# A change to a kernel

A Trainium2 kernel in raw Bass. Each change is traced through the code before it is run; then its result is given, and at the end why.

## The inputs

From the reference program:

~~~python
kernel_name = 'mk_seq_preln_d1_jaxref_r8_cb44a8'
~~~

The reference program's inputs, by name, type and shape:

~~~text
L0_attn_x: float32 [4, 1024, 128]
L0_attn_Wq: float32 [128, 128]
L0_attn_bq: float32 [128]
L0_attn_Wk: float32 [128, 128]
L0_attn_bk: float32 [128]
L0_attn_Wv: float32 [128, 128]
L0_attn_bv: float32 [128]
L0_attn_Wo: float32 [128, 128]
L0_attn_bo: float32 [128]
L0_attn_m: float32 [16]
L0_ffn_router_w: float32 [16, 128]
L0_ffn_gate_up_proj: float32 [16, 128, 256]
L0_ffn_down_proj: float32 [16, 128, 128]
L0_ffn_shared_gate_w: float32 [512, 128]
L0_ffn_shared_up_w: float32 [512, 128]
L0_ffn_shared_down_w: float32 [128, 512]
~~~

## The kernel

This version passes the check below. Parts that the changes do not touch are left out, as marked.

~~~python
from contextlib import ExitStack
import numpy as np
import concourse.bass as bass
from concourse import mybir
ALU = mybir.AluOpType
ACT = mybir.ActivationFunctionType
AX = mybir.AxisListType
F32 = mybir.dt.float32
F32R = mybir.dt.float32r
I32 = mybir.dt.int32
P = 128
def build_block(nc, x, Wq, bq, Wk, bk, Wv, bv, Wo, bo, m, router_w, gate_up, down, shared_gate, shared_up,
                shared_down, out):
    B, S, D = x.shape
    HEADS = m.shape[0]
    HD = D // HEADS
    E, _, F2 = gate_up.shape
    F = F2 // 2
    SF = shared_gate.shape[0]
    T = B * S
    NT = T // P
    TB = S // P
    Q = 4
# ... lines 24 to 47 stand in the diff
        def sb(name, shape, dt=F32):
            return ctx.enter_context(nc.sbuf_tensor(name, shape, dt))
        def sem(name):
            return ctx.enter_context(nc.semaphore(name))
        xres = sb("xres", [P, NT, D])
        h_rows = sb("h_rows", [P, NT, W])
        hT = sb("hT", [P, 2, T], F32R)
# ... lines 55 to 62 left out
        ident = sb("ident", [P, P])
        before = sb("before", [P, P])
        ones = sb("ones", [P, P])
        eps_col = sb("eps_col", [P, 1])
        zero_col = sb("zero_col", [P, 1])
        rwT = sb("rwT", [P, 2, E], F32R)
        sgT = sb("sgT", [P, 2, SF], F32R)
# ... lines 70 to 76 stand in the diff
        yT = sb("yT", [P, 512])
        top = sb("top", [P, NT])
# ... lines 79 to 96 stand in the diff
        ktop = [sb(f"ktop{i}", [P, n]) for i, n in enumerate(sizes)]
# ... lines 98 to 104 stand in the diff
            w_raw = sb_a("w_raw", [P, 2, EC, F2])
            qkv = sb_a("qkv", [P, QRING, Q, QKV])
            sq = sb_a("sq", [P, Q, 2 * D])
            xT = sb_a("xT", [P, 2, Q * P])
            hT_raw = sb_a("hT_raw", [P, 2, Q * P])
            qT = sb_a("qT", [P, RING, Q * P])
            ss = sb_a("ss", [P, 2, Q, 2 * HEADS])
            rn = sb_a("rn", [P, 2, Q, 2 * HEADS])
            vkm = sb_a("vkm", [P, 2, D])
            wb = sb_a("wb", [P, 2, D])
            w_qkv = sb_a("w_qkv", [P, QKV])
            b_qkv = sb_a("b_qkv", [P, QKV])
            center = sb_a("center", [P, P])
# ... lines 118 to 123 stand in the diff
            sg_in = sb_a("sg_in", [P, KC, D])
# ... lines 125 to 143 stand in the diff
        ld_wd, ld_m = sem("ld_wd"), sem("ld_m")
# ... lines 145 to 151 stand in the diff
        var1, std1, rstd1 = sem("var1"), sem("std1"), sem("rstd1")
        center_rdy, wc_mm, wc_rdy, bo_add = sem("center_rdy"), sem("wc_mm"), sem("wc_rdy"), sem("bo_add")
        xT_mm, xT_sb = sem("xT_mm"), sem("xT_sb")
        qkv_mm, qkv_sb, sq_done, ss_done = sem("qkv_mm"), sem("qkv_sb"), sem("sq_done"), sem("ss_done")
        ssum, nrm, rn_rdy = sem("ssum"), sem("nrm"), sem("rn_rdy")
        v_rdy, q_rdy = sem("v_rdy"), sem("q_rdy")
        vk_mm, vkm_rdy, wb_mm, wb_rdy = sem("vk_mm"), sem("vkm_rdy"), sem("wb_mm"), sem("wb_rdy")
        qT_mm, qT_sb, y_mm, x1_rdy = sem("qT_mm"), sem("qT_sb"), sem("y_mm"), sem("x1_rdy")
# ... lines 160 to 182 stand in the diff
        STEPS = NQ + 3
        SPLIT_STEPS = (2, 4, 6, 8)
        def live(c):
            return 0 <= c < NQ
        def attended(s):
            return [c for c in range(NQ) if min(c + 3, NQ + 1) == s]
        def turned(s):
            return [c for c in range(NQ) if min(c + 4, NQ + 2) == s]
        turns = [("x", 0), ("x", 1)]
        for s in range(1, STEPS):
            turns += [("h", c) for c in turned(s)] + [("x", s + 1)] * live(s + 1)
# ... lines 194 to 215 stand in the diff
                sp.dma_start(xres[:, Q * c:Q * c + Q, :], x_rows[:, Q * c:Q * c + Q, :]).then_inc(ld_x[c], 16)
                if c == 0:
                    for n, b in enumerate((bq, bk, bv)):
                        sp.dma_start(b_qkv[:, D * n:D * n + D], b.partition_broadcast(P)).then_inc(ld_b, 16)
                if c == 1:
                    sp.dma_start(b_o[:], bo.partition_broadcast(P)).then_inc(ld_wo, 16)
                    sp.dma_start(w_o[:], Wo).then_inc(ld_wo, 16)
            sp.dma_start(sg_in[:], shared_gate.rearrange("(k f) h -> f k h", f=P)).then_inc(ld_ws, 16)
# ... lines 224 to 264 stand in the diff
            g.memset(eps_col[:], EPS)
            g.memset(zero_col[:], 0.0).then_inc(k_col, 1)
            g.memset(ident[:], 0.0)
            g.memset(before[:], 1.0)
            g.memset(ones[:], 1.0)
# ... lines 270 to 277 stand in the diff
                            pattern=[[1, P]], channel_multiplier=-1)
            g.affine_select(out=head_mask[:], in_=head_mask[:], compare_op=ALU.is_ge, fill=0.0, base=0,
                            pattern=[[-HD, HEADS], [0, HD]], channel_multiplier=1).then_inc(k_pool, 1)
# ... lines 281 to 293 stand in the diff
                            pattern=[[HD, HEADS], [0, HD]], channel_multiplier=-1).then_inc(k_pool, 1)
            def scale_heads(c, col, r_col, done):
                pool.wait_ge(rn_rdy, c + 1)
                v = qkv[:, c % QRING, :, col:col + D].rearrange("p j (n d) -> p j n d", d=HD)
                r = rn[:, c % 2, :, r_col:r_col + HEADS].unsqueeze(3).broadcast_to([P, Q, HEADS, HD])
                g.tensor_tensor(v, v, r, ALU.mult).then_inc(done, 1)
            def add_bo(c):
# ... lines 301 to 305 left out
                g.tensor_tensor(r, r, b_o[:].unsqueeze(1).broadcast_to([P, Q, D]), ALU.add).then_inc(bo_add, 1)
            def hT_lo(c):
                pool.wait_ge(hT_hi_rdy, c + 1)
                g.tensor_tensor(hT[:, 1, 512 * c:512 * c + 512], hT_raw[:, c % 2],
                                hT[:, 0, 512 * c:512 * c + 512].bitcast(F32), ALU.subtract).then_inc(hT_rdy, 1)
# ... lines 311 to 315 left out
            def scale_h(c):
                t = slice(Q * c, Q * c + Q)
                pool.wait_ge(score_rdy, 1)
                pool.wait_ge(xT_mm, turn_no["h", c])
                g.tensor_tensor(h_rows[:, t, 0:D], h_rows[:, t, 0:D], score[:, t].unsqueeze(2).broadcast_to([P, Q, D]),
                                ALU.mult).then_inc(hs_pool, 1)
            for s in range(STEPS):
# ... lines 323 to 327 left out
                if live(s - 1):
                    add_bo(s - 1)
                if s in SPLIT_STEPS:
# ... lines 331 to 338 stand in the diff
                    pool.wait_ge(hs_pool, t // Q + 1)
                else:
                    pool.wait_ge(hs_rdy, t - Q * POOL_QUADS + 1)
                if t >= 2:
# ... lines 343 to 361 stand in the diff
            act.dma_start(m_col[:], m.unsqueeze(1).broadcast_to([HEADS, HD])).then_inc(ld_m, 16)
            for dst, src in ((w_qkv[:, 0:D], Wq), (w_qkv[:, D:2 * D], Wk), (w_qkv[:, 2 * D:QKV], Wv)):
                act.dma_start(dst, src).then_inc(ld_wa, 16)
            act.wait_ge(xT_mm, turn_no["x", 0])
            a.copy(xT[:, 0], ps_xT[:]).then_inc(xT_sb, 1)
# ... lines 367 to 370 left out
            a.activation(m_tmp[:, 3:4], m_tmp[:, 2:3], ACT.Exp, bias=zero_col[:],
                         scale=-float(np.log(S))).then_inc(ach, 1)
# ... lines 373 to 376 left out
            def norm_h(c):
                act.wait_ge(rstd2, c + 1)
                for t in tiles(c):
                    last = a.activation(h_rows[:, t, 0:D], xres[:, t, :], ACT.Identity, bias=nm2[:, t:t + 1],
                                        scale=rs2[:, t:t + 1])
                last.then_inc(h_rdy, 1)
            def xT_copy(c):
# ... lines 384 to 386 left out
                a.copy(xT[:, c % 2], ps_xT[:]).then_inc(xT_sb, 1)
            def hT_hi(c):
# ... lines 389 to 391 left out
                a.copy(hT_raw[:, c % 2], ps_xT[:]).then_inc(xT_sb, 1)
                act.wait_ge(xT_sb, turn_no["h", c])
                a.copy(hT[:, 0, 512 * c:512 * c + 512], hT_raw[:, c % 2]).then_inc(hT_hi_rdy, 1)
# ... lines 395 to 424 left out
            def silu_shared(c, k):
                n = c * KC + k
                act.wait_ge(s_gu_mm, n + 1)
                a.activation(sg_act[:, k % 2], pair[:, 2 * (k % 2)], ACT.Silu).then_inc(s_silu, 1)
# ... lines 429 to 470 left out
            act.wait_ge(score_rdy, 2)
            act.wait_ge(xT_mm, 2 * NQ)
            for t in range(Q * POOL_QUADS, NT):
                row = h_rows[:, t, 0:D]
                a.activation(row, row, ACT.Copy, scale=score[:, t:t + 1]).then_inc(hs_rdy, 1)
            hi_shared(0, 2)
            silu_shared(0, 3)
            def yT_copy(c):
                act.wait_ge(s_dn_mm, (c + 1) * KC)
                a.copy(yT[:], ps_yT[:]).then_inc(yT_sb, 1)
            def shared(lo, hi):
                if lo > 0:
                    hi_shared(lo, 0)
                    for k in range(2, KC):
                        silu_shared(lo, k)
                        hi_shared(lo, k - 1)
                for c in range(lo + 1, hi):
                    silu_shared(c, 0)
                    hi_shared(c - 1, KC - 1)
                    silu_shared(c, 1)
                    hi_shared(c, 0)
                    yT_copy(c - 1)
                    for k in range(2, KC):
# ... lines 494 to 521 stand in the diff
            links = [0]
            def link(ins):
                links[0] += 1
                ins.then_inc(dch, 1)
                dve.wait_ge(dch, links[0])
            def stats(c, st, mv, done):
                for t in tiles(c):
                    last = v.bn_stats(st[:, t, :], xres[:, t, :])
                link(last)
                for t in tiles(c):
                    last = v.bn_aggr(mv[:, t, :], st[:, t, :])
                last.then_inc(done, 1)
# ... lines 534 to 540 left out
            def h_scales(c):
# ... lines 542 to 544 left out
                v.scalar_tensor_tensor(out=nm2[:, t], in0=mv2[:, t, 0], scalar=-1.0, in1=rs2[:, t], op0=ALU.mult,
                                       op1=ALU.mult).then_inc(rstd2, 1)
            def take_qkv(c):
# ... lines 548 to 553 left out
                for j, t in enumerate(tiles(c)):
                    if j % 2 == 0:
                        dve.wait_ge(qkv_mm, 2 * c + j // 2 + 1)
                    last = v.scalar_tensor_tensor(out=qkv[:, c % QRING, j, :], in0=pair[:, j, 0:QKV],
                                                  scalar=rs1[:, t:t + 1], in1=b_qkv[:], op0=ALU.mult, op1=ALU.add)
                    if j % 2:
                        last.then_inc(qkv_sb, 1)
# ... lines 561 to 588 left out
            def act_shared(c, k):
                dve.wait_ge(s_silu, c * KC + k + 1)
                if not (isinstance(c, int) and c == 0 and k < 2):
                    dve.wait_ge(s_spl_rdy, c * KC + k - 1)
                v.tensor_tensor(s_act[:, k % 2], pair[:, 2 * (k % 2) + 1], sg_act[:, k % 2], ALU.mult
                                ).then_inc(s_act_rdy, 1)
# ... lines 595 to 632 left out
            v.engine_nop().then_inc(y_free, 1)
            logits = ps_log[:].rearrange("p (t e) -> p t e", e=E)
            def choose(i):
                t, n = PARTS[i], sizes[i]
                dve.wait_ge(log_mm, t.stop // Q)
                v.tensor_reduce(top[:, t], logits[:, t, :], AX.X, ALU.max).then_inc(top_rdy, 1)
                dve.wait_ge(top_rdy, i + 1)
# ... lines 640 to 653 left out
            def place(i):
# ... lines 655 to 657 left out
                v.tensor_tensor(pos[:, PARTS[i]], first[:, PARTS[i]], ahead[:, PARTS[i]], ALU.add).then_inc(pos_rdy, 1)
            dve.wait_ge(k_pool, 2)
            choose(0)
            act_shared(0, 0)
            act_shared(0, 1)
            lo_shared(0, 0)
            count_ahead(0)
            lo_shared(0, 1)
            choose(1)
            v.tensor_tensor(cnt[:], cnt_part[:, 0], cnt_part[:, 1], ALU.add).then_inc(cnt_rdy, 1)
# ... lines 668 to 698 stand in the diff
                v.tensor_tensor(r, ps_y[:].rearrange("p (j d) -> p j d", d=D), r, ALU.add).then_inc(y_free, 1)
            def shared(lo, hi):
                if lo > 0:
                    lo_shared(lo, 0)
                    for k in range(2, KC):
                        act_shared(lo, k)
                        lo_shared(lo, k - 1)
                for c in range(lo + 1, hi):
                    act_shared(c, 0)
                    lo_shared(c - 1, KC - 1)
                    act_shared(c, 1)
                    lo_shared(c, 0)
                    act_shared(c, 2)
                    lo_shared(c, 1)
                    add_shared(c - 1)
# ... lines 714 to 749 stand in the diff
            pe.wait_ge(k_id, 1)
            def center_weights():
                pe.wait_ge(center_rdy, 1)
                pe.wait_ge(ld_wa, 16 * 3)
                te.matmul(pair[:, 0, 0:QKV], center[:], w_qkv[:], start=True, stop=True).then_inc(wc_mm, 1)
            def turn(src, kind, c):
                n = turn_no[kind, c]
# ... lines 757 to 762 left out
                for j, t in enumerate(tiles(c)):
                    last = te.transpose(ps_xT[:, P * j:P * j + P], src[:, t, 0:D], ident[:])
                last.then_inc(xT_mm, 1)
            def project(c):
# ... lines 767 to 769 left out
                for j in range(Q):
                    if j % 2 == 0 and c >= 1:
                        pe.wait_ge(qkv_sb, 2 * (c - 1) + j // 2 + 1)
                    last = te.matmul(pair[:, j, 0:QKV], xT[:, c % 2, P * j:P * j + P], w_c[:], start=True, stop=True)
                    if j % 2:
                        last.then_inc(qkv_mm, 1)
            def v_by_k(c):
# ... lines 777 to 780 left out
                for j in range(Q):
                    last = te.matmul(ps_vk[:, 0:D], qkv[:, c % QRING, j, 2 * D:QKV], qkv[:, c % QRING, j, D:2 * D],
                                     start=(h == 0 and j == 0), stop=(h == QB - 1 and j == Q - 1))
                last.then_inc(vk_mm, 1)
            def fold_wo(b):
# ... lines 786 to 788 left out
                te.matmul(ps_vk[:, D:2 * D], vkm[:, b % 2], w_o[:], start=True, stop=True).then_inc(wb_mm, 1)
            def turn_q(c):
# ... lines 791 to 795 left out
                for j in range(Q):
                    last = te.transpose(ps_qy[:, P * j:P * j + P], qkv[:, c % QRING, j, 0:D], ident[:])
                last.then_inc(qT_mm, 1)
            def attend(c):
# ... lines 800 to 803 left out
                for j in range(Q):
                    last = te.matmul(ps_qy[:, P * j:P * j + P], qT[:, c % RING, P * j:P * j + P], wb[:, c // QB % 2],
                                     start=True, stop=True)
                last.then_inc(y_mm, 1)
            def split_product(out, lhs, rhs):
                te.matmul(out, lhs[:, 0], rhs[:, 0], start=True, stop=False)
                te.matmul(out, lhs[:, 0], rhs[:, 1], start=False, stop=False)
                return te.matmul(out, lhs[:, 1], rhs[:, 0], start=False, stop=True)
            def route(c):
# ... lines 813 to 815 left out
                for t in tiles(c):
                    last = split_product(ps_log[:, E * t:E * t + E], hT[:, :, P * t:P * t + P], rwT)
                last.then_inc(log_mm, 1)
            def turn_weights(n):
# ... lines 820 to 823 left out
                if n == 3:
                    last = te.transpose(setup_bank[:, 0:E], rw_in[:], ident[0:E, 0:E])
                else:
                    for k in range(KC):
                        src = (sg_in[:, k, :], su_in[:, k, :], sd_in[:, P * k:P * k + P])[n]
                        last = te.transpose(setup_bank[:, P * k:P * k + P], src, ident[:])
                last.then_inc(su_mm, 1)
            def gate_up_shared(c, k):
                n = c * KC + k
                if not (isinstance(c, int) and n < 2):
                    pe.wait_ge(s_act_rdy, n - 1)
                h = hT[:, :, bass.ds(c * 512, 512)]
                split_product(pair[:, 2 * (k % 2)], sgT[:, :, P * k:P * k + P], h)
                split_product(pair[:, 2 * (k % 2) + 1], suT[:, :, P * k:P * k + P], h).then_inc(s_gu_mm, 1)
# ... lines 838 to 848 left out
            for s in range(STEPS):
# ... lines 850 to 855 left out
                if s == NQ + 1:
                    pe.wait_ge(qkv_sb, 2 * NQ)
# ... lines 858 to 880 left out
            pe.wait_ge(cnt_rdy, 1)
            te.matmul(ps_vk[:, 0:E], before[:], cnt[:], start=True, stop=True)
            te.matmul(ps_vk[:, 32:32 + E], ones[:], cnt[:], start=True, stop=True).then_inc(cnt_mm, 1)
            gate_up_shared(0, 3)
            down_shared(0, 1)
            def turn_y(c, first=False):
                pe.wait_ge(yT_sb, c + 1)
                pe.wait_ge(y_free, c + 1)
                for j in range(Q):
                    last = te.transpose(ps_y[:, P * j:P * j + P], yT[:, P * j:P * j + P], ident[:])
                last.then_inc(yT_mm, 1)
            def shared(lo, hi):
                if lo > 0:
                    for k in range(2, KC):
                        gate_up_shared(lo, k)
                        down_shared(lo, k - 2)
                for c in range(lo + 1, hi):
                    gate_up_shared(c, 0)
                    down_shared(c - 1, KC - 2)
                    gate_up_shared(c, 1)
                    down_shared(c - 1, KC - 1)
                    gate_up_shared(c, 2)
                    turn_y(c - 1)
# ... lines 904 to 962 stand in the diff
def kernel(**inputs):
    import concourse.bacc as bacc
    from concourse.bass_utils import run_bass_kernel_spmd
    nc = bacc.Bacc("TRN2", target_bir_lowering=False, num_devices=1)
    arrays = {name: np.ascontiguousarray(inputs[name]) for name in _INS}
    args = [nc.dram_tensor(name, a.shape, F32, kind="ExternalInput").ap() for name, a in arrays.items()]
    out = nc.dram_tensor("out", arrays["L0_attn_x"].shape, F32, kind="ExternalOutput").ap()
    build_block(nc, *args, out)
    return run_bass_kernel_spmd(nc, [arrays], core_ids=[0]).results[0]["out"]
~~~

## The check

Each version is built for the chip and then run in the instruction-level simulator with its race detector on. The run must end, and the outputs must be finite and agree with the reference within bounds. A version can fail by a data race, a semaphore race, a deadlock, NaN or inf, wrong values, a read of memory that it has not written, or a refusal by the build. The simulator fills memory that was never written with NaN and refuses most reads of bytes that still belong to an earlier tile.

## Change 1, to the kernel above

~~~diff
--- before.py
+++ after.py
@@ -24,24 +24,22 @@
     NQ = NT // Q
     QB = TB // Q
     KC = SF // P
-    NG = -(-(NT + E - 1) // Q)
-    SLOT_TILES = NG * Q
-    SLOTS = SLOT_TILES * P
+    NW = NT + E - 1
+    NG = -(-NW // Q)
+    XRING = NQ
+    LAG = E // Q
     QKV = 3 * D
     W = D + 1
     QRING = 2
     RING = 3
     EPS = 1e-5
     EC = 4
-    C1 = 5
-    ZERO_LOADS = 8
-    ZW = SLOT_TILES * W // ZERO_LOADS
-    POOL_FINAL = NQ - 4
     POOL_QUADS = 5
     EARLY = NQ - 2
-    assert D == P and F == P and QB == 2 and NG == 12 and KC == 4
-    x_slots = nc.dram_tensor("x_slots", (SLOTS, W), F32, kind="Internal").ap()
-    y_rows = nc.dram_tensor("y_rows", (1 + T + SLOTS, D), F32, kind="Internal").ap()
+    assert D == P and F == P and QB == 2 and NG == 12 and KC == 4 and LAG == 4
+    x_slots = nc.dram_tensor("x_slots", (T + P, W), F32, kind="Internal").ap()
+    down_rows = down.rearrange("e f h -> (e f) h")
+    out_by_token = out.rearrange("b s d -> (b s) d")
     x_rows = x.rearrange("b (j p) d -> p (b j) d", p=P)
     out_rows = out.rearrange("b (j p) d -> p (b j) d", p=P)
     with ExitStack() as ctx:
@@ -70,7 +68,6 @@
         suT = sb("suT", [P, 2, SF], F32R)
         sdT = sb("sdT", [P, 2, KC * D], F32R)
         w_gu = sb("w_gu", [P, 2, E, F2], F32R)
-        w_dn = sb("w_dn", [P, E, D])
         sg_act = sb("sg_act", [P, 2, 512])
         s_act = sb("s_act", [P, 2, 512])
         s_spl = sb("s_spl", [P, 2, 2, 512], F32R)
@@ -79,18 +76,23 @@
         score = sb("score", [P, NT])
         cnt = sb("cnt", [P, E])
         cnt_part = sb("cnt_part", [P, 2, E])
-        tot_i = sb("tot_i", [P, E], I32)
-        til_i = sb("til_i", [P, E], I32)
-        til = sb("til", [P, E])
-        til_end = sb("til_end", [P, E])
+        tot_i = sb("tot_i", [1, E], I32)
+        til_i = sb("til_i", [1, E], I32)
+        til = sb("til", [1, E])
+        til_end = sb("til_end", [1, E])
+        tot = sb("tot", [1, E])
+        pad = sb("pad", [1, E])
+        end = sb("end", [P, E])
         base = sb("base", [P, 2, E])
         ahead = sb("ahead", [P, NT])
         first = sb("first", [P, NT])
         pos = sb("pos", [P, NT], I32)
-        eid_f = sb("eid_f", [1, SLOT_TILES])
-        eid = sb("eid", [1, NG + 3, 2, Q], I32)
+        past_n = sb("past_n", [1, NG * Q])
+        past_pad = sb("past_pad", [1, NG * Q])
+        win_col = sb("win_col", [1, NG * Q])
+        win_e = sb("win_e", [1, NG * Q], I32)
+        win_c = sb("win_c", [1, NG * Q], I32)
         rank_key = sb("rank_key", [P, NT, E])
-        free_row = sb("free_row", [P, SLOT_TILES])
         PARTS = (slice(0, Q * EARLY), slice(Q * EARLY, NT))
         sizes = [part.stop - part.start for part in PARTS]
         run_mask = [sb(f"run_mask{i}", [P, E, n]) for i, n in enumerate(sizes)]
@@ -98,7 +100,8 @@
         hot = [sb(f"hot{i}", [P, E, n]) for i, n in enumerate(sizes)]
         run = [sb(f"run{i}", [P, E, n]) for i, n in enumerate(sizes)]
         key = [r[:].rearrange("p e t -> p (e t)").rearrange("p (t e) -> p t e", e=E) for r in run]
-        tile_no = sb("tile_no", [1, SLOT_TILES, E])
+        win_no = sb("win_no", [1, NG * Q, E])
+        win_start = sb("win_start", [1, NG * Q])
         with ExitStack() as attention:
             def sb_a(name, shape, dt=F32):
                 return attention.enter_context(nc.sbuf_tensor(name, shape, dt))
@@ -118,6 +121,7 @@
             w_c = sb_a("w_c", [P, QKV])
             b_o = sb_a("b_o", [P, D])
             m_col = sb_a("m_col", [P, 1])
+            zero_rows = sb_a("zero_rows", [P, W])
             m_tmp = sb_a("m_tmp", [P, 4])
             head_mask = sb_a("head_mask", [P, D])
             rw_in = sb_a("rw_in", [E, D])
@@ -125,19 +129,19 @@
             su_in = sb_a("su_in", [P, KC, D])
             sd_in = sb_a("sd_in", [P, SF])
         xgT = sb("xgT", [P, 2, 2, Q * P], F32R)
+        w_dn = sb("w_dn", [P, NW, D])
+        ids = sb("ids", [P, NT])
+        y_all = sb("y_all", [P, T + P])
         e_actT = sb("e_actT", [P, 2, Q * P])
-        xg = sb("xg", [P, 2, Q, W])
-        eg_act = sb("eg_act", [P, 2, Q, F])
-        e_act = sb("e_act", [P, 2, Q, F])
-        yg = sb("yg", [P, SLOT_TILES, D])
-        home = sb("home", [P, SLOT_TILES], I32)
-        away = sb("away", [P, SLOT_TILES])
-        past = sb("past", [1, SLOT_TILES, E])
+        eg_act = sg_act[:].rearrange("p r (j f) -> p r j f", f=F)
+        e_act = s_act[:].rearrange("p r (j f) -> p r j f", f=F)
+        home = sb("home", [P, NT], I32)
+        past = sb("past", [1, NG * Q, E])
         bank = [ctx.enter_context(nc.psum_tensor(f"bank{i}", [P, 512], F32)) for i in range(4)]
         pair = ctx.enter_context(nc.psum_tensor("quad_banks", [P, 4, 512], F32))
         ps_xT, ps_qy, ps_vk, ps_log = bank
         ps_yT, ps_y = bank[0], bank[1]
-        ps_gT, ps_aT, ps_yg = bank[3], bank[1], bank[2]
+        ps_gT, ps_aT, ps_eT, ps_yg = bank[3], bank[1], bank[0], bank[2]
         setup_bank = bank[3]
         ld_x = [sem(f"ld_x{c}") for c in range(NQ)]
         ld_we = [sem(f"ld_we{n}") for n in range(E // EC)]
@@ -145,7 +149,7 @@
         ld_b, ld_wo, ld_wa, ld_ws = sem("ld_b"), sem("ld_wo"), sem("ld_wa"), sem("ld_ws")
         we_hi, we_lo = sem("we_hi"), sem("we_lo")
         k_col, k_id, k_pool, k_ids = sem("k_col"), sem("k_id"), sem("k_pool"), sem("k_ids")
-        z_done, zero_st = sem("z_done"), sem("zero_st")
+        k_set = sem("k_set")
         dch = sem("dch")
         ach = sem("ach")
         m_step = sem("m_step")
@@ -160,23 +164,22 @@
         var2, std2, rstd2, h_rdy = sem("var2"), sem("std2"), sem("rstd2"), sem("h_rdy")
         su_mm, su_cp, su_lo, log_mm = sem("su_mm"), sem("su_cp"), sem("su_lo"), sem("log_mm")
         hT_hi_rdy, hT_rdy = sem("hT_hi_rdy"), sem("hT_rdy")
-        top_rdy, score_rdy, hs_rdy, cnt_rdy, cnt_mm, pos_rdy, eid_rdy = (
+        top_rdy, score_rdy, hs_rdy, cnt_rdy, cnt_mm, pos_rdy, win_rdy = (
             sem("top_rdy"), sem("score_rdy"), sem("hs_rdy"), sem("cnt_rdy"), sem("cnt_mm"), sem("pos_rdy"),
-            sem("eid_rdy"))
+            sem("win_rdy"))
         log_read = sem("log_read")
         hs_pool, scat = sem("hs_pool"), [sem("scat0"), sem("scat1")]
         s_gu_mm, s_silu, s_act_rdy, s_hi, s_spl_rdy, s_dn_mm = (
             sem("s_gu_mm"), sem("s_silu"), sem("s_act_rdy"), sem("s_hi"), sem("s_spl_rdy"), sem("s_dn_mm"))
         yT_sb, yT_mm, y_free = sem("yT_sb"), sem("yT_mm"), sem("y_free")
-        xg_ld = [sem("xg_ld0"), sem("xg_ld1")]
-        gT_mm, gT_sb, e_gu_mm, e_silu, e_act_rdy = (
-            sem("gT_mm"), sem("gT_sb"), sem("e_gu_mm"), sem("e_silu"), sem("e_act_rdy"))
-        gT_hi = sem("gT_hi")
-        aT_mm, aT_sb, e_dn_mm, yg_rdy = sem("aT_mm"), sem("aT_sb"), sem("e_dn_mm"), sem("yg_rdy")
-        away_rdy, home_rdy, back = sem("away_rdy"), sem("home_rdy"), [sem("back0"), sem("back1")]
-        ld_y = [sem(f"ld_y{c}") for c in range(NQ)]
-        fin_pool = sem("fin_pool")
-        fin, out_st = sem("fin"), sem("out_st")
+        xg_ld = [sem(f"xg_ld{r}") for r in range(XRING)]
+        gT_mm, gT_hi, gT_sb, x_pad = sem("gT_mm"), sem("gT_hi"), sem("gT_sb"), sem("x_pad")
+        ld_ids = sem("ld_ids")
+        e_gu_mm, e_silu, e_act_rdy = sem("e_gu_mm"), sem("e_silu"), sem("e_act_rdy")
+        aT_mm, aT_sb, eT_mm, eT_sb, yg_mm, yg_rdy = (
+            sem("aT_mm"), sem("aT_sb"), sem("eT_mm"), sem("eT_sb"), sem("yg_mm"), sem("yg_rdy"))
+        home_rdy, back = sem("home_rdy"), [sem("back0"), sem("back1")]
+        out_st = sem("out_st")
         block = ctx.enter_context(nc.Block())
         def tiles(c):
             return range(Q * c, Q * c + Q)
@@ -194,22 +197,34 @@
         turn_no = {turn: n + 1 for n, turn in enumerate(turns)}
         def slots(dram, g):
             return dram[bass.ds(g * (Q * P), Q * P), :].rearrange("(j p) d -> p j d", p=P)
+        def window_experts(q, engine):
+            _, vals = nc.values_load_multi_w_load_instructions(
+                win_e[0:1, Q * q:Q * q + Q], engines=(engine,), min_val=0, max_val=(E - 1) * D,
+                skip_runtime_bounds_check_because="VectorE made them as D * min(a count of experts, E - 1)")
+            return vals
+        def window_columns(q, engine):
+            _, vals = nc.values_load_multi_w_load_instructions(
+                win_c[0:1, Q * q:Q * q + Q], engines=(engine,), min_val=0, max_val=T,
+                skip_runtime_bounds_check_because="VectorE made them as min(the window's first slot, T)")
+            return vals
         def gate_up_banks(par):
             return pair[:, 2 * par:2 * par + 2, :].rearrange("p a (b n) -> p (a b) n", b=2)
-        def over_groups(step, eng, filler=lambda k: None):
-            step(0, 1, (1, 0))
-            step(1, 0, (2, 1, 0))
-            step(1, 1, (3, 2, 1, 0))
-            step(2, 0)
-            step(2, 1)
-            for i in range(3, NG // 2):
-                step(i, 0)
-                step(i, 1)
-            step(NG // 2, 0, (3, 2, 1))
-            filler(0)
-            step(NG // 2, 1, (3, 2))
-            filler(1)
-            step(NG // 2 + 1, 0, (3,))
+        def windows(q):
+            return range(Q * q, min(Q * q + Q, NW))
+        def over_windows(turn_x, gate_up, turn_act, down, turn_back):
+            turn_x(0)
+            turn_x(1)
+            for k in range(NG + 3):
+                if k >= LAG + 3:
+                    turn_back(k - LAG - 3)
+                if k + 2 < NG:
+                    turn_x(k + 2)
+                if k < NG:
+                    gate_up(k)
+                if 0 <= k - 1 < NG:
+                    turn_act(k - 1)
+                if 0 <= k - 2 < NG:
+                    down(k - 2)
         @block.sync
         def _(sp):
             for c in range(NQ):
@@ -224,41 +239,41 @@
             sp.dma_start(su_in[:], shared_up.rearrange("(k f) h -> f k h", f=P)).then_inc(ld_ws, 16)
             sp.dma_start(sd_in[:], shared_down).then_inc(ld_ws, 16)
             sp.dma_start(rw_in[:], router_w).then_inc(ld_ws, 16)
-            sp.wait_ge(z_done, 1)
-            rows = x_slots.rearrange("(p r) d -> p (r d)", p=P)
-            zeros = w_raw[:, 1].rearrange("p e n -> p (e n)")
-            for i in range(ZERO_LOADS):
-                sp.dma_start(rows[:, i * ZW:(i + 1) * ZW], zeros[:, 0:ZW]).then_inc(zero_st, 16)
+            sp.wait_ge(k_set, 1)
+            sp.dma_start(x_slots[T:T + P, :], zero_rows[:]).then_inc(x_pad, 16)
             for n in range(E // EC):
-                if n == 1:
-                    sp.wait_ge(zero_st, 16 * ZERO_LOADS)
                 if n >= 2:
                     sp.wait_ge(we_lo, n - 1)
                 e = slice(n * EC, n * EC + EC)
                 sp.dma_start(w_raw[:, n % 2], gate_up[e].rearrange("e h f -> h e f")).then_inc(ld_we[n], 16)
-            sp.dma_start(w_dn[:], down.rearrange("e f h -> f e h")).then_inc(ld_wd, 16)
-            def load_group(g, par):
-                sp.dma_start(xg[:, par], slots(x_slots, g)).then_inc(xg_ld[par], 16)
-            def experts(i, par, stages=(3, 2, 1, 0)):
-                g = i * 2 + par
-                if 0 in stages:
-                    if not (isinstance(i, int) and g < 2):
-                        sp.wait_ge(gT_mm, g - 1)
-                        sp.wait_ge(home_rdy, g - 1)
-                    load_group(g, par)
+            sp.wait_ge(win_rdy, 1)
+            for q in range(NG):
+                experts = window_experts(q, mybir.EngineType.SP)
+                for j, n in enumerate(windows(q)):
+                    sp.dma_start(w_dn[:, n, :], down_rows[bass.ds(experts[j], P), :]).then_inc(ld_wd, 16)
+            def store(c):
+                sp.wait_ge(y_free, c + 2)
+                sp.dma_start(out_rows[:, Q * c:Q * c + Q, :], xres[:, Q * c:Q * c + Q, :]).then_inc(out_st, 16)
+            for c in range(NQ - 2):
+                store(c)
             for landed in scat:
                 sp.wait_ge(landed, 16 * NT // 2)
-            experts(0, 0, (0,))
-            over_groups(experts, sp)
+            sp.wait_ge(x_pad, 16)
+            def load_windows(q):
+                cols = window_columns(q, mybir.EngineType.SP)
+                if q >= XRING:
+                    sp.wait_ge(gT_mm, q - XRING + 1)
+                for j, n in enumerate(windows(q)):
+                    sp.dma_start(h_rows[:, n % NT, :], x_slots[bass.ds(cols[j], P), :]).then_inc(xg_ld[q % XRING], 16)
+            sp.wait_ge(win_rdy, 2)
+            load_windows(0)
+            load_windows(1)
+            for c in range(NQ - 2, NQ):
+                store(c)
+            for q in range(2, NG):
+                load_windows(q)
             for landed in back:
-                sp.wait_ge(landed, 16 * SLOT_TILES // 2)
-            y_home = y_rows[1:1 + T, :].rearrange("(j p) d -> p j d", p=P)
-            for c in [c for two in zip(range(POOL_FINAL), range(POOL_FINAL, NQ)) for c in two]:
-                sp.dma_start(h_rows[:, Q * c:Q * c + Q, 0:D], y_home[:, Q * c:Q * c + Q, :]).then_inc(ld_y[c], 16)
-            for c in range(POOL_FINAL):
-                sp.wait_ge(fin_pool, c + 1)
-                sp.dma_start(out_rows[:, Q * c:Q * c + Q, :], xres[:, Q * c:Q * c + Q, :]).then_inc(out_st, 16)
-            sp.wait_ge(out_st, 16 * NQ)
+                sp.wait_ge(landed, 16 * NT // 2)
         @block.gpsimd
         def _(pool):
             g = nc.gpsimd
@@ -270,8 +285,8 @@
             g.memset(head_mask[:], 1.0)
             for mask in run_mask:
                 g.memset(mask[:], 1.0)
-            g.memset(w_raw[:, 1], 0.0).then_inc(z_done, 1)
-            pool.wait_ge(z_done, 1)
+            g.memset(zero_rows[:], 0.0).then_inc(k_set, 1)
+            pool.wait_ge(k_set, 1)
             g.affine_select(out=ident[:], in_=ident[:], compare_op=ALU.not_equal, fill=1.0, base=0,
                             pattern=[[-1, P]], channel_multiplier=1).then_inc(k_id, 1)
             g.affine_select(out=before[:], in_=before[:], compare_op=ALU.is_gt, fill=0.0, base=0,
@@ -281,13 +296,13 @@
             for mask, n in zip(run_mask, sizes):
                 g.affine_select(out=mask[:], in_=mask[:], compare_op=ALU.not_equal, fill=0.0, base=0,
                                 pattern=[[0, E], [1, n]], channel_multiplier=0)
-            g.iota(h_rows[:, :, D], pattern=[[P, NT]], base=1, channel_multiplier=1,
-                   allow_small_or_imprecise_dtypes=True).then_inc(k_ids, 1)
-            g.iota(free_row[:], pattern=[[P, SLOT_TILES]], base=1 + T, channel_multiplier=1,
+            g.iota(h_rows[:, :, D], pattern=[[P, NT]], base=0, channel_multiplier=1,
                    allow_small_or_imprecise_dtypes=True).then_inc(k_ids, 1)
             g.iota(rank_key[:], pattern=[[0, NT], [-1, E]], base=E, channel_multiplier=0,
                    allow_small_or_imprecise_dtypes=True)
-            g.iota(tile_no[:], pattern=[[1, SLOT_TILES], [0, E]], base=0, channel_multiplier=0,
+            g.iota(win_no[:], pattern=[[1, NG * Q], [0, E]], base=0, channel_multiplier=0,
+                   allow_small_or_imprecise_dtypes=True)
+            g.iota(win_start[:], pattern=[[P, NG * Q]], base=0, channel_multiplier=0,
                    allow_small_or_imprecise_dtypes=True)
             pool.wait_ge(k_pool, 1)
             g.affine_select(out=head_mask[:], in_=head_mask[:], compare_op=ALU.is_ge, fill=0.0, base=HD - 1,
@@ -331,8 +346,7 @@
                     split_lo(SPLIT_STEPS.index(s))
             for c in range(POOL_QUADS):
                 scale_h(c)
-            pool.wait_ge(zero_st, 16 * ZERO_LOADS)
-            pool.wait_ge(k_ids, 2)
+            pool.wait_ge(k_ids, 1)
             for t in range(NT):
                 pool.wait_ge(pos_rdy, 1 if t < Q * EARLY else 2)
                 if t < Q * POOL_QUADS:
@@ -343,19 +357,15 @@
                     pool.wait_ge(scat[t % 2], 16 * (t // 2))
                 g.indirect_dma_start(out=x_slots, out_offset=bass.IndirectOffsetOnAxis(ap=pos[:, t:t + 1], axis=0),
                                      in_=h_rows[:, t, :], in_offset=None).then_inc(scat[t % 2], 16)
-            for g_no in range(NG):
-                pool.wait_ge(home_rdy, g_no + 1)
-                pool.wait_ge(yg_rdy, g_no + 1)
-                for n in range(Q * g_no, Q * g_no + Q):
-                    if n >= 2:
-                        pool.wait_ge(back[n % 2], 16 * (n // 2))
-                    g.indirect_dma_start(out=y_rows, out_offset=bass.IndirectOffsetOnAxis(ap=home[:, n:n + 1], axis=0),
-                                         in_=yg[:, n, :], in_offset=None).then_inc(back[n % 2], 16)
-            for c in range(POOL_FINAL):
-                pool.wait_ge(ld_y[c], 16)
-                pool.wait_ge(y_free, c + 2)
-                r = xres[:, Q * c:Q * c + Q, :]
-                g.tensor_tensor(r, r, h_rows[:, Q * c:Q * c + Q, 0:D], ALU.add).then_inc(fin_pool, 1)
+            pool.wait_ge(out_st, 16 * NQ)
+            for n in range(NT):
+                if n % Q == 0:
+                    pool.wait_ge(home_rdy, 1)
+                    pool.wait_ge(yg_rdy, n // Q + 1)
+                if n >= 2:
+                    pool.wait_ge(back[n % 2], 16 * (n // 2))
+                g.indirect_dma_start(out=out_by_token, out_offset=bass.IndirectOffsetOnAxis(ap=home[:, n:n + 1], axis=0),
+                                     in_=xres[:, n, :], in_offset=None, compute_op=ALU.add).then_inc(back[n % 2], 16)
         @block.scalar
         def _(act):
             a = nc.scalar
@@ -494,28 +504,35 @@
                         silu_shared(c, k)
                         hi_shared(c, k - 1)
                 hi_shared(hi - 1, KC - 1)
-                if hi < NQ:
-                    experts(0, 0, (0,))
                 yT_copy(hi - 1)
-            def experts(i, par, stages=(3, 2, 1, 0)):
-                g = i * 2 + par
-                if 0 in stages:
-                    act.wait_ge(gT_mm, g + 1)
-                    a.copy(xgT[:, par, 0], ps_gT[:]).then_inc(gT_hi, 1)
-                if 1 in stages:
-                    act.wait_ge(e_gu_mm, g)
-                    a.activation(eg_act[:, (par - 1) % 2], gate_up_banks((par - 1) % 2)[:, :, 0:F],
-                                 ACT.Silu).then_inc(e_silu, 1)
-                if 3 in stages:
-                    act.wait_ge(e_dn_mm, g - 2)
-                    a.copy(yg[:, bass.ds((g - 3) * Q, Q), :], ps_yg[:].rearrange("p (j d) -> p j d", d=D)
-                           ).then_inc(yg_rdy, 1)
-            shared(0, C1)
-            over_groups(experts, act, lambda k: silu_shared(C1, k))
-            shared(C1, NQ)
-            for c in range(POOL_FINAL, NQ):
-                act.wait_ge(fin, c - POOL_FINAL + 1)
-                act.dma_start(out_rows[:, Q * c:Q * c + Q, :], xres[:, Q * c:Q * c + Q, :]).then_inc(out_st, 16)
+            def x_hi(g):
+                act.wait_ge(gT_mm, g + 1)
+                if g >= 2:
+                    act.wait_ge(e_gu_mm, g - 1)
+                n = len(windows(g)) * P
+                a.copy(xgT[:, g % 2, 0, 0:n], ps_gT[:, 0:n]).then_inc(gT_hi, 1)
+            def silu_experts(q):
+                act.wait_ge(e_gu_mm, q + 1)
+                if q >= 2:
+                    act.wait_ge(e_act_rdy, q - 1)
+                n = len(windows(q))
+                a.activation(eg_act[:, q % 2, 0:n], gate_up_banks(q % 2)[:, 0:n, 0:F], ACT.Silu).then_inc(e_silu, 1)
+            def place_y(q):
+                cols = window_columns(q, mybir.EngineType.Activation)
+                act.wait_ge(eT_mm, q + 1)
+                for j, n in enumerate(windows(q)):
+                    if n >= 1:
+                        act.wait_ge(eT_sb, n)
+                    a.copy(y_all[:, bass.ds(cols[j], P)], ps_eT[:, P * j:P * j + P]).then_inc(eT_sb, 1)
+            def nothing(q):
+                pass
+            shared(0, NQ)
+            for landed in scat:
+                act.wait_ge(landed, 16 * NT // 2)
+            act.dma_start(ids[:], x_slots[0:T, D:W].rearrange("(t p) o -> p (t o)", p=P),
+                          allow_slow_non_contiguous=True).then_inc(ld_ids, 16)
+            act.wait_ge(win_rdy, 2)
+            over_windows(x_hi, silu_experts, nothing, place_y, nothing)
         @block.vector
         def _(dve):
             v = nc.vector
@@ -668,31 +685,28 @@
             act_shared(0, 2)
             count_ahead(1)
             dve.wait_ge(cnt_mm, 1)
-            link(v.tensor_scalar(tot_i[:], ps_vk[:, 32:32 + E], float(P - 1), None, ALU.add))
-            link(v.tensor_scalar(til_i[:], tot_i[:], P.bit_length() - 1, None, ALU.logical_shift_right))
-            link(v.tensor_copy(til[:], til_i[:]))
-            link(v.tensor_tensor_scan(til_end[:], ones[:, 0:E], til[:], 0.0, ALU.mult, ALU.add))
-            link(v.tensor_tensor(base[:, 0], til_end[:], til[:], ALU.subtract))
-            link(v.tensor_scalar(base[:, 0], base[:, 0], float(P), -1.0, ALU.mult, ALU.add))
+            link(v.tensor_tensor_scan(end[:], ones[:, 0:E], ps_vk[:, 32:32 + E], 0.0, ALU.mult, ALU.add))
+            link(v.scalar_tensor_tensor(out=base[:, 0], in0=end[:], scalar=-1.0, in1=ps_vk[:, 32:32 + E], op0=ALU.add,
+                                        op1=ALU.subtract))
             link(v.tensor_tensor(base[:, 0], ps_vk[:, 0:E], base[:, 0], ALU.add))
             link(v.tensor_tensor(base[:, 1], cnt_part[:, 0], base[:, 0], ALU.add))
             place(0)
             place(1)
             lo_shared(0, 2)
             act_shared(0, 3)
-            link(v.tensor_tensor(past[:], til_end[0:1, :].unsqueeze(1).broadcast_to([1, SLOT_TILES, E]), tile_no[:],
-                                 ALU.is_le))
-            link(v.tensor_reduce(eid_f[:], past[:], AX.X, ALU.add))
-            by_group = eid_f[:].rearrange("o (g j) -> o g j", j=Q)
-            v.tensor_scalar(eid[:, 3:NG + 3, 0], by_group, float(E - 1), float(D), ALU.min, ALU.mult
-                            ).then_inc(eid_rdy, 1)
-            v.tensor_scalar(eid[:, 1:NG + 1, 1], by_group, float(E - 1), float(D), ALU.min, ALU.mult
-                            ).then_inc(eid_rdy, 1)
-            def add_experts(c):
-                dve.wait_ge(ld_y[c], 16)
-                dve.wait_ge(y_free, c + 2)
-                r = xres[:, Q * c:Q * c + Q, :]
-                v.tensor_tensor(r, r, h_rows[:, Q * c:Q * c + Q, 0:D], ALU.add).then_inc(fin, 1)
+            link(v.tensor_scalar(tot_i[:], ps_vk[0:1, 32:32 + E], float(P - 1), None, ALU.add))
+            link(v.tensor_scalar(til_i[:], tot_i[:], P.bit_length() - 1, None, ALU.logical_shift_right))
+            link(v.tensor_copy(til[:], til_i[:]))
+            link(v.tensor_tensor_scan(til_end[:], ones[0:1, 0:E], til[:], 0.0, ALU.mult, ALU.add))
+            link(v.scalar_tensor_tensor(out=pad[:], in0=til[:], scalar=float(P), in1=ps_vk[0:1, 32:32 + E], op0=ALU.mult,
+                                        op1=ALU.subtract))
+            link(v.tensor_tensor(past[:], til_end[:].unsqueeze(1).broadcast_to([1, NG * Q, E]), win_no[:], ALU.is_le))
+            link(v.tensor_reduce(past_n[:], past[:], AX.X, ALU.add))
+            v.tensor_scalar(win_e[:], past_n[:], float(E - 1), float(D), ALU.min, ALU.mult).then_inc(win_rdy, 1)
+            link(v.tensor_tensor(past[:], past[:], pad[:].unsqueeze(1).broadcast_to([1, NG * Q, E]), ALU.mult))
+            link(v.tensor_reduce(past_pad[:], past[:], AX.X, ALU.add))
+            link(v.tensor_tensor(win_col[:], win_start[:], past_pad[:], ALU.subtract))
+            v.tensor_scalar(win_c[:], win_col[:], float(T), None, ALU.min).then_inc(win_rdy, 1)
             def add_shared(c):
                 dve.wait_ge(yT_mm, c + 1)
                 r = xres[:, bass.ds(c * Q, Q), :]
@@ -714,36 +728,38 @@
                     act_shared(c, 3)
                     lo_shared(c, 2)
                 lo_shared(hi - 1, KC - 1)
-                if hi < NQ:
-                    dve.wait_ge(k_ids, 2)
-                    experts(0, 0, (0,))
-                else:
-                    for c in range(POOL_FINAL, NQ - 1):
-                        add_experts(c)
                 add_shared(hi - 1)
-            def experts(i, par, stages=(3, 2, 1, 0)):
-                g = i * 2 + par
-                if 0 in stages:
-                    dve.wait_ge(xg_ld[par], (i + 1) * 16)
-                    here = bass.ds(g * Q, Q)
-                    v.scalar_tensor_tensor(out=away[:, here], in0=xg[:, par, :, D], scalar=0.0, in1=free_row[:, here],
-                                           op0=ALU.is_equal, op1=ALU.mult).then_inc(away_rdy, 1)
-                    dve.wait_ge(away_rdy, g + 1)
-                    v.tensor_tensor(home[:, here], xg[:, par, :, D], away[:, here], ALU.add).then_inc(home_rdy, 1)
-                    dve.wait_ge(gT_hi, g + 1)
-                    v.tensor_tensor(xgT[:, par, 1], ps_gT[:], xgT[:, par, 0].bitcast(F32), ALU.subtract
-                                    ).then_inc(gT_sb, 1)
-                if 1 in stages:
-                    dve.wait_ge(e_silu, g)
-                    v.tensor_tensor(e_act[:, (par - 1) % 2], gate_up_banks((par - 1) % 2)[:, :, F:F2],
-                                    eg_act[:, (par - 1) % 2], ALU.mult).then_inc(e_act_rdy, 1)
-                if 2 in stages:
-                    dve.wait_ge(aT_mm, g - 1)
-                    v.tensor_copy(e_actT[:, par], ps_aT[:]).then_inc(aT_sb, 1)
-            shared(0, C1)
-            over_groups(experts, dve, lambda k: act_shared(C1, k))
-            shared(C1, NQ)
-            add_experts(NQ - 1)
+            def x_lo(g):
+                n = len(windows(g)) * P
+                dve.wait_ge(gT_hi, g + 1)
+                if g >= 2:
+                    dve.wait_ge(e_gu_mm, g - 1)
+                v.tensor_tensor(xgT[:, g % 2, 1, 0:n], ps_gT[:, 0:n], xgT[:, g % 2, 0, 0:n].bitcast(F32), ALU.subtract
+                                ).then_inc(gT_sb, 1)
+            def act_experts(q):
+                n = len(windows(q))
+                dve.wait_ge(e_silu, q + 1)
+                if q >= 2:
+                    dve.wait_ge(aT_mm, q - 1)
+                v.tensor_tensor(e_act[:, q % 2, 0:n], gate_up_banks(q % 2)[:, 0:n, F:F2], eg_act[:, q % 2, 0:n], ALU.mult
+                                ).then_inc(e_act_rdy, 1)
+            def copy_actT(q):
+                n = len(windows(q)) * P
+                dve.wait_ge(aT_mm, q + 1)
+                if q >= 2:
+                    dve.wait_ge(eT_mm, q - 1)
+                v.tensor_copy(e_actT[:, q % 2, 0:n], ps_aT[:, 0:n]).then_inc(aT_sb, 1)
+            def copy_back(s):
+                if s == 0:
+                    dve.wait_ge(ld_ids, 16)
+                    v.tensor_copy(home[:], ids[:]).then_inc(home_rdy, 1)
+                    dve.wait_ge(out_st, 16 * NQ)
+                dve.wait_ge(yg_mm, s + 1)
+                v.tensor_copy(xres[:, Q * s:Q * s + Q, :], ps_yg[:].rearrange("p (j d) -> p j d", d=D)).then_inc(yg_rdy, 1)
+            def nothing(q):
+                pass
+            shared(0, NQ)
+            over_windows(x_lo, act_experts, copy_actT, nothing, copy_back)
         @block.tensor
         def _(pe):
             te = nc.tensor
@@ -904,59 +920,55 @@
                     down_shared(c, 0)
                     gate_up_shared(c, 3)
                     down_shared(c, 1)
-                if hi < NQ:
-                    experts(0, 0, (0,))
                 down_shared(hi - 1, KC - 2)
                 down_shared(hi - 1, KC - 1)
                 turn_y(hi - 1)
-            def columns(g, which):
-                _, vals = nc.values_load_multi_w_load_instructions(
-                    eid_flat[0:1, bass.ds((g * 2 + which) * Q, Q)], engines=(mybir.EngineType.PE,), min_val=0,
-                    max_val=(E - 1) * D,
-                    skip_runtime_bounds_check_because="VectorE made them as D * min(a count of experts, E - 1)")
-                return vals
-            eid_flat = eid[:].rearrange("o g s j -> o (g s j)")
             gu_cols = w_gu[:].rearrange("p s e c -> p s (e c)")
-            dn_cols = w_dn[:].rearrange("p e c -> p (e c)")
-            def experts(i, par, stages=(3, 2, 1, 0)):
-                g = i * 2 + par
-                if 0 in stages:
-                    pe.wait_ge(xg_ld[par], (i + 1) * 16)
-                    if not (isinstance(g, int) and g == 0):
-                        pe.wait_ge(gT_sb, g)
-                    for j in range(Q):
-                        mm = te.transpose(ps_gT[:, P * j:P * j + P], xg[:, par, j, 0:D], ident[:])
-                    mm.then_inc(gT_mm, 1)
-                if 1 in stages:
-                    cols = columns(g, 1)
+            def turn_x(g):
+                pe.wait_ge(xg_ld[g % XRING], 16 * (len(windows(g)) + Q * (g // XRING)))
+                if g >= 1:
                     pe.wait_ge(gT_sb, g)
-                    for j in range(Q):
-                        mm = split_product(gate_up_banks((par - 1) % 2)[:, j, :],
-                                           xgT[:, (par - 1) % 2, :, P * j:P * j + P],
-                                           gu_cols[:, :, bass.ds(cols[j] * 2, F2)])
-                    mm.then_inc(e_gu_mm, 1)
-                if 3 in stages:
-                    cols = columns(g, 0)
-                    pe.wait_ge(aT_sb, g - 2)
-                    if not (isinstance(g, int) and g == 3):
-                        pe.wait_ge(yg_rdy, g - 3)
-                    for j in range(Q):
-                        mm = te.matmul(ps_yg[:, P * j:P * j + P], e_actT[:, (par - 3) % 2, P * j:P * j + P],
-                                       dn_cols[:, bass.ds(cols[j], D)], start=True, stop=True)
-                    mm.then_inc(e_dn_mm, 1)
-                if 2 in stages:
-                    pe.wait_ge(e_act_rdy, g - 1)
-                    if not (isinstance(g, int) and g == 2):
-                        pe.wait_ge(aT_sb, g - 2)
-                    for j in range(Q):
-                        mm = te.transpose(ps_aT[:, P * j:P * j + P], e_act[:, par, j, :], ident[:])
-                    mm.then_inc(aT_mm, 1)
-            shared(0, C1)
-            pe.wait_ge(eid_rdy, 2)
+                for j, n in enumerate(windows(g)):
+                    last = te.transpose(ps_gT[:, P * j:P * j + P], h_rows[:, n % NT, 0:D], ident[:])
+                last.then_inc(gT_mm, 1)
+            def gate_up_experts(q):
+                experts = window_experts(q, mybir.EngineType.PE)
+                pe.wait_ge(gT_sb, q + 1)
+                if q >= 2:
+                    pe.wait_ge(e_act_rdy, q - 1)
+                for j, n in enumerate(windows(q)):
+                    last = split_product(gate_up_banks(q % 2)[:, j, :], xgT[:, q % 2, :, P * j:P * j + P],
+                                         gu_cols[:, :, bass.ds(experts[j] * 2, F2)])
+                last.then_inc(e_gu_mm, 1)
+            def turn_act(q):
+                pe.wait_ge(e_act_rdy, q + 1)
+                if q >= 1:
+                    pe.wait_ge(aT_sb, q)
+                for j, n in enumerate(windows(q)):
+                    last = te.transpose(ps_aT[:, P * j:P * j + P], e_act[:, q % 2, j, :], ident[:])
+                last.then_inc(aT_mm, 1)
+            def down_experts(q):
+                pe.wait_ge(aT_sb, q + 1)
+                if q >= 1:
+                    pe.wait_ge(eT_sb, Q * q)
+                for j, n in enumerate(windows(q)):
+                    last = te.matmul(ps_eT[:, P * j:P * j + P], w_dn[:, n, :],
+                                     e_actT[:, q % 2, P * j:P * j + P], start=True, stop=True)
+                last.then_inc(eT_mm, 1)
+            def turn_back(s):
+                pe.wait_ge(eT_sb, min(Q * (s + LAG + 1), NW))
+                if s >= 1:
+                    pe.wait_ge(yg_rdy, s)
+                for j in range(Q):
+                    at = P * (Q * s + j)
+                    last = te.transpose(ps_yg[:, P * j:P * j + P], y_all[:, at:at + P], ident[:])
+                last.then_inc(yg_mm, 1)
+            shared(0, NQ)
+            pe.wait_ge(y_free, NQ + 1)
+            pe.wait_ge(win_rdy, 2)
             pe.wait_ge(we_lo, E // EC)
-            pe.wait_ge(ld_wd, 16)
-            over_groups(experts, pe, lambda k: gate_up_shared(C1, k))
-            shared(C1, NQ)
+            pe.wait_ge(ld_wd, 16 * NW)
+            over_windows(turn_x, gate_up_experts, turn_act, down_experts, turn_back)
 _INS = ["L0_attn_x", "L0_attn_Wq", "L0_attn_bq", "L0_attn_Wk", "L0_attn_bk", "L0_attn_Wv", "L0_attn_bv", "L0_attn_Wo",
         "L0_attn_bo", "L0_attn_m", "L0_ffn_router_w", "L0_ffn_gate_up_proj", "L0_ffn_down_proj",
         "L0_ffn_shared_gate_w", "L0_ffn_shared_up_w", "L0_ffn_shared_down_w"]
~~~

### Trace

1. Hunks in order.
 - Constants: NW, XRING, LAG added. `x_slots` shrinks to T+P rows, `y_rows` goes, and `down_rows` and `out_by_token` are new views.
 - SBUF: `w_dn` becomes [P, NW, D] and moves behind the attention stack. `ids`, `y_all`, `zero_rows`, `win_*`, `pad`, `end` are new. `eg_act`/`e_act` alias `sg_act`/`s_act`.
 - PSUM: `ps_eT` is bank0.
 - Semaphores: `k_set`, `win_rdy`, `x_pad`, `ld_ids`, `eT_*`, `yg_mm` and eight `xg_ld`.
 - SP: pad store, per-window `w_dn` loads, stores of `xres`, window loads into `h_rows`.
 - Pool: zero wait removed, accumulating scatter into `out`.
 - ACT, DVE, PE: a new window pipeline, and DVE window arithmetic.

2. Sizes. E//Q = 4 with EC = 4 gives E = 16. NG = 12 and QB = 2 give NT = 32, NQ = 8, T = 4096, NW = 47. Windows of q = 11 are 44..46, three of them. `win_e` and `win_c` have 48 entries, so a load of four at q = 11 stays inside.

3. Space. Post-attention region: 8192 + 24064 + 128 + 16896 + 4096 + 128 + 3072 = 56576 bytes. Before it was about 52640, while the outer part loses 8192 for `w_dn` and gains under 2 KiB. The total shrinks.

4. Does `w_dn` land on live attention data? `w_raw` is 2·4·256·4 = 8192 bytes and `xgT` is 8192, so `w_dn` spans 8192..32256: `qkv`, `sq`, `xT` and most of `hT_raw`. SP waits `win_rdy` 1, which follows `cnt_mm`, `choose(1)`, `log_mm` 8 and hence `hT_rdy`. The last `hT_raw` reader is `hT_lo`, which increments `hT_rdy`. The attention chain precedes the normalised rows. `xgT` over `w_raw`: ACT writes after `gT_mm`, and PE waits `we_lo` 4 first. `zero_rows` lies near 48 KiB, under `y_all` (32384..49280). SP waits `x_pad` before any window load, and `place_y` follows those loads.

5. Pool no longer waits for zeroed rows. Can scatter and pad store collide? Pad rows are T..T+P-1. Positions are `first + ahead`, where `first` is `end` - 1 - the total count + the `before` count for the token's expert (plus `cnt_part[:, 0]` in the second part), dense in 0..4095. The rows are disjoint. Two scatters were already in flight to distinct rows of this tensor in the passing code. The iotas `win_no` and `win_start` stand before the second `k_pool` increment, and DVE waits `k_pool` 2.

6. DVE arithmetic. `tensor_tensor_scan` and both `scalar_tensor_tensor` forms have one PSUM input each. The Trainium skill's PSUM page allows VectorE at most one, so they are legal. Window n of expert e starts at 128n minus the pads of experts already past: `past` = `til_end <= n`, times `pad`, summed. For unused windows all 16 are past, the value is at least T, and min gives 4096. Expert index clamps to 15. `past` is rewritten only after its linked reduction. Bank 2 is next written by `turn_back(0)`, after PE waited `win_rdy` 2.

7. Window loads. `h_rows[:, n % 32]` at q = 0 starts after both `scat` reach 256, so every scatter has finished reading. q = 8 waits `gT_mm` 1, q = 11 waits 4. PE wait counts: g = 0 gives 64; g = 8 gives 16·(4+4) = 128; g = 11 gives 16·(3+4) = 112, matching 64 + 48. Each is the full sum of everything issued, so no partial fill can meet it.

8. Handover of banks and aliases. PE waits `y_free` 9, which is after `add_shared(7)`, so bank1 is free. `turn_y(7)` waited `yT_sb` 8, so bank0 is free. `sg_act`, `s_act` and `pair` readers of (7,3) precede `down_shared(7,3)`, hence `y_free` 9. Bank3's logits readers precede `win_rdy` 2.

9. Deadlock? PE start: `turn_x(0)`, `turn_x(1)` (needs `gT_sb` 1), k = 0: `turn_x(2)` needs `gT_sb` 2, then `gate_up(0)`. ACT `x_hi(2)` needs `e_gu_mm` 1, which that gives. Middle k = 7: `turn_back(0)` needs `eT_sb` 20, i.e. `place_y(4)`, in ACT trip 6, after `down(4)` in PE trip 6. `turn_x(9)` needs `gT_sb` 9 from `x_lo(8)`, in DVE trip 6. `turn_act(6)` needs `e_act_rdy` 7, from DVE trip 6; `down(5)` needs `aT_sb` 6, from DVE trip 6. Last k = 14: `turn_back(7)` needs min(48, 47) = 47, reached by `place_y(11)` in trip 13. SP's `store(6)`, `store(7)` need `y_free` 8, 9, which come from `shared(0, NQ)` without any window load. No cycle appears.

10. Ring reuse. `xgT` half g%2 waits `e_gu_mm` g-1. `pair` waits `e_act_rdy` q-1, and DVE reads after ACT. `eg_act` waits `e_act_rdy`, `e_act` waits `aT_mm`, `e_actT` waits `eT_mm`, each q-1. `ps_eT` waits `eT_sb` 4q. `ps_yg` waits `yg_rdy` s. All cover the previous tenant.

11. Is `y_all` final when turned back? Overrun columns of a window are rewritten by the next expert's window, and `act.wait_ge(eT_sb, n)` orders them. A window n ≥ 4s+20 starts at no less than 128(4s+20) − 15·127 = 512s + 655, past 512s + 511. So no later window touches the tile being read, and every column of that tile has been covered.

12. Output. `h_rows[:, :, D]` now starts at 0, and t·128 + p is the flat token index of `out_by_token`. `ids[p, t]` is the id of slot 128t + p, matching the transposed tile. `copy_back(0)` waits `ld_ids` and `out_st` 128 before overwriting `xres`. Pool waits `out_st` 128, `home_rdy` and `yg_rdy`. The DMA page of the Trainium skill makes accumulation SWDGE only and requires unique indices; this is Pool, and the ids are a permutation. Two in flight touch different rows. SP waits both `back` at 256.

13. Operand orientation: `w_dn[:, n, :]` is [f, h] and `e_actT` is [f, slot], giving [h, slot], then a transpose back. Row offsets 128·e into `(e f)` are right as F = D. Whether the rearrange of the one-column `ids` source builds rests on the builder; no printed line speaks against it.

14. Forecast: nothing found fails. The riskiest new access is the overlapping dynamic write into `y_all` beside PE's reads, closed by `pe.wait_ge(eT_sb, min(Q * (s + LAG + 1), NW))`.

Verdict before the run: it passes the check (chance of passing: 80 in 100).

### Result

The version passed the check. It also gave the right result on a Trainium2 chip.

## Why change 1 passed

A near version failed with a data race:

~~~text
RaceCondition: Single-core race (core 0)
WRITE(y_all) without proper synchronization with prior op WRITE(y_all) which is Activation instruction #212, but this WRITE is only synchronized with Activation instructions through #208.
Prior Instruction I-1713 : ACT TensorCopy out=[dt.float32@y_all_set:R[Activation_tmp_1716][[4224, 128], [1, 128]]] in=[dt.float32@bank0_set+128:[[512, 128], [1, 128]]] 
Current Instruction I-1718 : ACT TensorCopy out=[dt.float32@y_all_set:R[Activation_tmp_1721][[4224, 128], [1, 128]]] in=[dt.float32@bank0_set+256:[[512, 128], [1, 128]]] 
~~~

From that version to this one:

~~~diff
--- before.py
+++ after.py
@@ -522,6 +522,7 @@
                 act.wait_ge(eT_mm, q + 1)
                 for j, n in enumerate(windows(q)):
-                    last = a.copy(y_all[:, bass.ds(cols[j], P)], ps_eT[:, P * j:P * j + P])
-                last.then_inc(eT_sb, 1)
+                    if n >= 1:
+                        act.wait_ge(eT_sb, n)
+                    a.copy(y_all[:, bass.ds(cols[j], P)], ps_eT[:, P * j:P * j + P]).then_inc(eT_sb, 1)
             def nothing(q):
                 pass
@@ -950,5 +951,5 @@
                 pe.wait_ge(aT_sb, q + 1)
                 if q >= 1:
-                    pe.wait_ge(eT_sb, q)
+                    pe.wait_ge(eT_sb, Q * q)
                 for j, n in enumerate(windows(q)):
                     last = te.matmul(ps_eT[:, P * j:P * j + P], w_dn[:, n, :],
@@ -956,5 +957,5 @@
                 last.then_inc(eT_mm, 1)
             def turn_back(s):
-                pe.wait_ge(eT_sb, s + LAG + 1)
+                pe.wait_ge(eT_sb, min(Q * (s + LAG + 1), NW))
                 if s >= 1:
                     pe.wait_ge(yg_rdy, s)
~~~

The weakest place is `y_all`. `win_c` packs windows without padding, so an expert's partly filled last window runs into columns that belong to the next window. The later copy must win there. The columns come from registers, as the message shows, so nothing in the code guarantees that two copies are disjoint.

The near version incremented `eT_sb` once per group. Its message pairs two ACT copies from `bank0` at offsets 128 and 256, both writing `y_all`. The later one was synchronized with ACT only through #208, while the earlier was #212. The rule behind the message: a later ACT write to the same bytes needs a wait or an explicit drain, even on one engine.

This version makes every copy increment `eT_sb` and puts `act.wait_ge(eT_sb, n)` before copy n. The count now runs to 47, so the consumers are rescaled. `down_experts` waits `Q * q` before reusing `ps_eT`. `turn_back` waits `min(Q * (s + LAG + 1), NW)`: 20 for s = 0 and 47 for s = 7. Windows not yet placed start at 512s + 655 or later, past the last column read, 512s + 511.

Whether the near version's unordered writes would corrupt data on a chip is not run.

The trace in hindsight. The forecast was right. Step 11 decided it: it saw that a window's overrun columns are rewritten by the next window and quoted `act.wait_ge(eT_sb, n)`, the line the near version lacked. Step 14 ranked PE's reads of `y_all` as riskiest, while the near run failed first on ACT's own writes; both waits are among the changed lines. Step 4 leaned on unprinted attention lines for the order before the normalised rows. The result settles step 13's doubt: the one-column `ids` load builds and gives the right ids.

To carry over. When copies on one engine write register-addressed ranges that may overlap, check that each waits for the one before it, and that every consumer's wait is rescaled when a semaphore goes from one increment per group to one per window.
